# Two attention layers, token mixing and a routed mixture of experts

A Trainium2 kernel in raw Bass, and a series of changes to it. Each change is traced through the code, then its result is given.

Five engine queues run side by side and are ordered only by counting semaphores. The first attention layer works in 22 tiles of up to 96 queries, for which PE issues maximum scores, exponent scores and value sums with a fixed `LEAD` between the first two, and a token-mixing stage and a second attention layer over all 2048 keys follow. The eight banks of `ps` are shared by all stages, and `XT`, `QA`, `KA` and `ring` are reused from stage to stage. In the expert stage PE issues 24 units through `gate_up` into banks 0 to 3, the scalar engine applies `Silu` to the gate bank, and `hidden_units` on the vector engine multiplies the result by the up bank. The semaphores `g_made`, `u_made`, `silu_ready` and `gu_ready` carry only counts, so a count stands for a unit as long as units are issued in index order.

## The inputs

The reference program's inputs, by name, type and shape:

~~~text
L0_attn_x: float32 [1, 2048, 128]
L0_attn_w_qkv: float32 [384, 128]
L0_attn_w_out: float32 [128, 128]
L0_attn_gamma: float32 [128]
L0_attn_beta: float32 [128]
L0_ffn_W_r: float32 [128, 128]
L0_ffn_W_k: float32 [128, 128]
L0_ffn_W_v: float32 [128, 128]
L0_ffn_mu_r: float32 [128]
L0_ffn_mu_k: float32 [128]
L1_attn_Wq: float32 [128, 128]
L1_attn_Wk: float32 [128, 128]
L1_attn_Wv: float32 [128, 128]
L1_attn_Wp: float32 [128, 128]
L1_attn_bp: float32 [128]
L1_ffn_router_w: float32 [16, 128]
L1_ffn_correction_bias: float32 [16]
L1_ffn_gate_w: float32 [16, 128, 32]
L1_ffn_up_w: float32 [16, 128, 32]
L1_ffn_down_w: float32 [16, 32, 128]
L1_ffn_shared_gate_w: float32 [256, 128]
L1_ffn_shared_up_w: float32 [256, 128]
L1_ffn_shared_down_w: float32 [128, 256]
~~~

## The kernel

This version passes the check below. Parts that the changes do not touch are left out, as marked.

~~~python
from contextlib import ExitStack
import concourse.bass as bass
import numpy as np
from concourse import mybir
F32 = mybir.dt.float32
BF16 = mybir.dt.bfloat16
U32 = mybir.dt.uint32
ALU = mybir.AluOpType
ACT = mybir.ActivationFunctionType
AX = mybir.AxisListType
P = 128
T, C = 2048, 128
NT = T // P
H, HD = 16, 8
PAD = 16
CHUNK = 512
NC = T // CHUNK
TPC = CHUNK // P
EPS = 1e-5
HIGH, MID, LOW = range(3)
PAIRS = [(HIGH, HIGH), (HIGH, MID), (HIGH, LOW), (MID, HIGH), (MID, MID), (LOW, HIGH)]
RUNS = [[(0, 3, HIGH, 0), (3, 2, MID, 0), (5, 1, LOW, 0)], [(0, 3, HIGH, 1), (3, 2, HIGH, 1), (5, 1, HIGH, 0)]]
ROW_BIAS = HD * len(PAIRS)
ROW_MAX = ROW_BIAS + 3
ROW_PAD = ROW_MAX + 3
KR = 96
WK = PAD + T + PAD
HALF = 16
QB = P - 2 * HALF
NB = -(-T // QB)
G = 4
HG = H // G
VC = HD + 1
SECOND_HALF = (PAD + T // 2 - P) // QB + 1
ADD_LAG, STAT_LAG, NORM_LAG, TURN_LAG, KEEP_LAG = 3, 6, 7, 10, 9
FIRST_UNIT = list(range(0, 32, 2)) + list(range(1, 32, 2))
MASKED = -1e30
A_BANKS = (0, 1, 7)
LAST_BANKS = (4, 5, 0, 1)
E, TOPK, EG, TOPG, HE, HS = 16, 4, 4, 2, 32, 256
MT_R = E * HE // P
MT_S = HS // P
MT = MT_R + MT_S
EARLY = 14
MT_ORDER = list(range(MT_R, MT)) + list(range(MT_R))
class Count:
    def __init__(self, eng, sem, base=0):
        self.eng, self.sem, self.n = eng, sem, base
    def up(self, ins):
        ins.then_inc(self.sem, 1)
        self.n = self.n + 1
    def settle(self):
        self.eng.wait_ge(self.sem, self.n)
def build(nc, a, out):
    ctx = ExitStack()
    with ctx:
        def sb(name, shape, dt=F32):
            return ctx.enter_context(nc.sbuf_tensor(name, shape, dt))
        def sem(name):
            return ctx.enter_context(nc.semaphore(name))
        QA = sb("QA", [P, H, T], BF16)
        KA = sb("KA", [P, H, WK], BF16)
        X = sb("X", [P, NT, C])
        big = sb("big", [P, G * T])
        OT = big[:, :].rearrange("p (g n) -> p g n", g=G)
        q_parts = big[:, 0:3 * T // 2].bitcast(BF16).rearrange("p (i n) -> p i n", i=3)
        k_parts = big[:, 3 * T // 2:3 * (T + WK) // 2].bitcast(BF16).rearrange("p (i n) -> p i n", i=3)
        V = sb("V", [P, NB, H, VC])
        V1 = V[:, 0:NT, :, :]
        ring = sb("ring", [P, 8 * CHUNK + 64])
        PR = ring[:, 0:8 * CHUNK].rearrange("p (b n) -> p b n", b=8)
        XT = ring[:, 0:WK]
        xhat = ring[:, WK:WK + 2 * CHUNK].rearrange("p (b t c) -> p b t c", b=2, t=TPC)
        resid = ring[:, WK + 2 * CHUNK:WK + 4 * CHUNK].rearrange("p (b n) -> p b n", b=2)
        masked = ring[0:QB, 4 * CHUNK:8 * CHUNK].rearrange("p (b h n) -> p b h n", b=G, h=HG)
        vflat = V[:, :, :, :].rearrange("p a b c -> p (a b c)")
# ... lines 77 to 83 left out
        GAMMA, BETA, MU_R, MU_K, OM_R, OM_K = (vecs[:, i:i + 1] for i in range(6))
# ... lines 85 to 107 left out
        upw = qaf[:, 512:1024]
        down = qaf[:, 1024:1536].rearrange("p (m c) -> p m c", m=MT_R)
        sgate = qaf[:, 1536:1792]
        sup = qaf[:, 1792:2048]
        sdown = qaf[:, 2048:2304].rearrange("p (m c) -> p m c", m=MT_S)
        router = qaf[:, 2304:2320]
        cbias = qaf[:, 2320:2336]
        spread = qaf[:, 2336:2336 + 256].bitcast(BF16).rearrange("p (m n) -> p m n", m=MT_R)
        combT = qaf[:, 2600:2600 + T // 2].bitcast(BF16)
        silu = qaf[:, 3700:3700 + 2 * CHUNK].rearrange("p (b n) -> p b n", b=2)
        hid = qaf[:, 4800:4800 + 3 * MT * CHUNK].rearrange("p (b m n) -> p b m n", b=3, m=MT)
        kaf = KA[:, :, :].rearrange("p h n -> p (h n)").bitcast(F32)
        rt = kaf[:, 0:16 * NT * E].rearrange("p (b t e) -> p b t e", b=16, t=NT)
        pre = kaf[:, 10 * NT * E:16 * NT * E].rearrange("p (b t e) -> p b t e", b=3, t=NT)
        combp = kaf[:, 16 * NT * E:16 * NT * E + NT * 24].bitcast(BF16).rearrange("p (t i) -> p t i", t=NT)
        ps = ctx.enter_context(nc.psum_tensor("ps", [P, 8, CHUNK], F32))
        q_kept = nc.dram_tensor("q_kept", [3, HD, H, T], BF16).ap()
        k_kept = nc.dram_tensor("k_kept", [3, HD, H, WK], BF16).ap()
# ... lines 126 to 142 left out
        L = range(2)
        qk_made = [sem(f"qk_made{n}") for n in L]
        high_ready = [sem(f"high_ready{n}") for n in L]
        resid_ready = [sem(f"resid_ready{n}") for n in L]
        mid_ready = [sem(f"mid_ready{n}") for n in L]
        low_ready = [sem(f"low_ready{n}") for n in L]
# ... lines 149 to 192 left out
        block = ctx.enter_context(nc.Block())
        def part(s, i, c):
            first = c * CHUNK + s * PAD
            return (q_parts, k_parts)[s][:, i, first:first + CHUNK]
        @block.sync
        def _(sp):
            def weight(dst, src, s=w_in):
                sp.dma_start(dst, src).then_inc(s, 16)
            sp.dma_start(X[:, 0:TPC, :], x_d[0]).then_inc(x_in[0], 16)
            weight(ident[:, :], a["ident"])
# ... lines 203 to 214 left out
            def operands(n):
# ... lines 216 to 246 left out
                for g in range(1, G):
                    for s in range(2):
                        kept, rows_of = (q_kept, QA) if s == 0 else (k_kept, KA)
                        heads = slice(g * HG, (g + 1) * HG)
                        for first, n_pairs, part_, step in RUNS[s]:
# ... lines 252 to 257 left out
                            dst = rows_of[rows, heads, :].rearrange("p h n -> p (h n)")
                            sp.dma_start(dst, src).then_inc(qk_in[n][g], 16)
            def load_pair(i, half_, heads, loaded):
                q_cols = slice(half_ * T // 2, (half_ + 1) * T // 2)
                k_cols = (slice(0, PAD + T // 2), slice(PAD + T // 2, WK))[half_]
                rows = slice(HD * i, HD * (i + 1))
                sp.dma_start(QA[rows, heads, q_cols], q_kept[PAIRS[i][0], :, heads, q_cols]).then_inc(loaded, 16)
                sp.dma_start(KA[rows, heads, k_cols], k_kept[PAIRS[i][1], :, heads, k_cols]).then_inc(loaded, 16)
# ... lines 266 to 283 left out
            sp.wait_ge(b_made[1], NC * G * NT * HG)
            for dst, name in ((gate, "gate"), (upw, "up"), (down, "down"), (sgate, "sgate"), (sup, "sup"),
                              (sdown, "sdown"), (router, "router"), (cbias, "cbias"), (spread, "spread")):
                sp.dma_start(dst, a[name]).then_inc(w_in, 16)
            for c in range(NC):
                sp.wait_ge(y_ready, c + 1)
# ... lines 290 to 292 left out
        def _(pe):
            def turn_xhat(n, c, banks):
                pe.wait_ge(xhat_ready[n], c + 1)
                if c >= 2:
                    pe.wait_ge(xt_ready[n], c - 1)
                for i in range(TPC):
                    mm = pe.transpose(ps[:, banks[c % 2], i * P:(i + 1) * P], xhat[:, c % 2, i, :], ident[:, :])
                mm.then_inc(turned[n], 1)
            def qk(n, c):
                pe.wait_ge(xt_ready[2 * n], c + 1)
                for s in range(2):
                    if c >= 1:
                        pe.wait_ge(resid_ready[n], 2 * (c - 1) + s + 1)
                        pe.wait_ge(high_ready[n], 2 * (c - 1) + s + 1)
                    pe.matmul(ps[:, 2 + s, :], wqkv[n][:, s * C:(s + 1) * C],
                              XT[:, PAD + c * CHUNK:PAD + (c + 1) * CHUNK], start=True, stop=True).then_inc(qk_made[n], 1)
            def values(n, blocks):
                for b in blocks:
                    k = b // 4
                    if b % 4 == 0 and k >= 2:
                        pe.wait_ge(v_ready[n], k - 1)
                    first = b * QB if n == 0 else PAD + b * P
                    nk = min(P, WK - first)
                    mm = pe.matmul(ps[0:nk, 4 + k % 2, (b % 4) * P:(b % 4 + 1) * P], XT[:, first:first + nk],
                                   wqkv[n][:, 2 * C:3 * C], start=True, stop=True)
                    if b % 4 == 3 or b == (NB if n == 0 else NT) - 1:
                        mm.then_inc(v_made[n], 1)
# ... lines 320 to 354 left out
            def a_scores(t, g):
                nq, k = min(QB, T - t * QB), HG * t + g
                nk = min(P, WK - t * QB)
                if g == 0 and t in (0, SECOND_HALF):
                    pe.wait_ge(qk_in[0][t // SECOND_HALF], 16 * 2 * len(PAIRS))
# ... lines 360 to 362 left out
                for hh in range(HG):
                    h = g * HG + hh
                    mm = pe.matmul(bank[:, hh, 0:nk], QA[0:KR, h, t * QB:t * QB + nq], KA[0:KR, h, t * QB:t * QB + nk],
                                   start=True, stop=True, skip_group_check=True)
                mm.then_inc(a_made[0], 1)
            def b_scores(t, g):
                nq, k = min(QB, T - t * QB), HG * t + g
                nk = min(P, WK - t * QB)
                if g == 0:
                    pe.wait_ge(mrow_in[0], 48 * (t + 1))
                if k >= 2:
                    pe.wait_ge(exp_done[0], k - 1)
                bank = ps[0:nk, 2 + g % 2, 0:HG * QB].rearrange("p (h n) -> p h n", h=HG)
                pe.matmul(bank, identb[:, 0:nk], maskB[:, :, :], start=True, stop=False, skip_group_check=True)
                for hh in range(HG):
                    h = g * HG + hh
                    mm = pe.matmul(bank[:, hh, 0:nq], KA[0:KR, h, t * QB:t * QB + nk], QA[0:KR, h, t * QB:t * QB + nq],
                                   start=False, stop=True, skip_group_check=True)
                mm.then_inc(b_made[0], 1)
            def sums(t, g):
                nq, k = min(QB, T - t * QB), HG * t + g
                nk = min(P, WK - t * QB)
                pe.wait_ge(exp_done[0], k + 1)
                if g == 0 and t >= 2:
                    pe.wait_ge(o_kept[0], t - 1)
                for hh in range(HG):
                    mm = pe.matmul(ps[32 * hh:32 * hh + VC, 4 + t % 2, g * QB:g * QB + nq], V[0:nk, t, g * HG + hh, :],
                                   PR[0:nk, g, hh * QB:hh * QB + nq], start=True, stop=True, skip_group_check=True)
                mm.then_inc(pv_done[0], 1)
            LEAD = 4
            for i in range(NB + LEAD + 1):
                for g in range(G):
                    if i < NB:
                        a_scores(i, g)
                    if g == 3 and 1 <= i <= NB:
                        pe.wait_ge(mparts_ready[0], i)
                        if i >= 2:
                            pe.wait_ge(mrow_ready[0], i - 1)
                        pe.transpose(ps[:, 6, :].bitcast(BF16)[0:48, 0:QB], mparts[0:QB, 0:48],
                                     identb[0:QB, 0:QB]).then_inc(mt_made[0], 1)
                    if LEAD <= i < NB + LEAD:
                        b_scores(i - LEAD, g)
                    k = HG * (i - LEAD) + g - 1
                    if 0 <= k < HG * NB:
                        sums(k // HG, k % HG)
            pe.wait_ge(o_kept[0], NB)
            def receptance_keys(c):
                pe.wait_ge(mixed, 2 * c + 1)
                if c == 0:
                    pe.wait_ge(x_ready[1], NT)
                else:
# ... lines 414 to 445 left out
            def a_tile(u, g, k, hh, qt, half_, q0):
                n = u * 32 + k
                if not isinstance(n, int) or n >= 2:
                    pe.wait_ge(a_read[1], n - 1)
                h = g * HG + hh
                for i in range(2):
                    k0 = PAD + half_ * 1024 + i * CHUNK
                    mm = pe.matmul(ps[:, 2 * (k % 2) + i, :], QA[0:KR, h, bass.ds(q0 + qt * P, P)],
                                   KA[0:KR, h, k0:k0 + CHUNK], start=True, stop=True)
                mm.then_inc(a_made[1], 1)
            def b_tile(u, g, kt, hh, q0, last):
                n = (u * NT + kt) * HG + hh
                if last and hh >= 2 and kt == 0:
                    pe.wait_ge(a_read[1], NC * G * 32)
                elif last and kt >= 1:
                    pe.wait_ge(exp_done[1], n - 3)
                elif not isinstance(n, int) or n >= 2:
                    pe.wait_ge(exp_done[1], n - 1)
                h = g * HG + hh
                bank = LAST_BANKS[hh] if last else 4 + hh % 2
                pe.matmul(ps[:, bank, :], KA[0:KR, h, PAD + kt * P:PAD + (kt + 1) * P],
                          QA[0:KR, h, bass.ds(q0, CHUNK)], start=True, stop=True).then_inc(b_made[1], 1)
            def sum_tile(u, g, kt):
                pe.wait_ge(exp_done[1], (u * NT + kt + 1) * HG)
                if kt == 0:
                    pe.wait_ge(o_kept[1], u + 1)
                for hh in range(HG):
                    mm = pe.matmul(ps[32 * hh:32 * hh + VC, 6, :], V1[:, kt, g * HG + hh, :],
                                   PR[:, (kt % 2) * HG + hh, :], start=(kt == 0), stop=(kt == NT - 1),
                                   skip_group_check=True)
                mm.then_inc(pv_done[1], 1)
            def turn_maxima(u):
                pe.wait_ge(mparts_ready[1], u + 1)
                if not isinstance(u, int) or u >= 1:
                    pe.wait_ge(mrow_ready[1], u)
                pe.transpose(ps[:, 7, :].bitcast(BF16)[:, 0:P], mparts[:, :], identb[:, :]).then_inc(mt_made[1], 1)
            A_ALL = [(hh, qt, hf) for hh in range(HG) for qt in range(4) for hf in range(2)]
            AHEAD, TURN_AT = 8, 13
# ... lines 484 to 486 left out
                def a_next(k):
                    s = AHEAD + k
                    g2 = g + 1 + s // 32
                    over = g2 >= G
                    if final and over:
                        return
                    a_tile(u + 1 + s // 32, g2 % G, s % 32, *A_ALL[s % 32], q0 + (CHUNK if over else 0))
# ... lines 494 to 536 left out
            sum_tile(NC * G - 1, G - 1, NT - 1)
            def gate_up(c, i):
                k, m = c * MT + i, MT_ORDER[i]
                cols = XT[:, PAD + c * CHUNK:PAD + (c + 1) * CHUNK]
                wg = gate[:, m * P:(m + 1) * P] if m < MT_R else sgate[:, (m - MT_R) * P:(m - MT_R + 1) * P]
                wu = upw[:, m * P:(m + 1) * P] if m < MT_R else sup[:, (m - MT_R) * P:(m - MT_R + 1) * P]
                if k >= 2:
                    pe.wait_ge(silu_ready, k - 1)
                pe.matmul(ps[:, k % 2, :], wg, cols, start=True, stop=True).then_inc(g_made, 1)
                if k >= 2:
                    pe.wait_ge(gu_ready, k - 1)
                pe.matmul(ps[:, 2 + k % 2, :], wu, cols, start=True, stop=True).then_inc(u_made, 1)
            def comb_rows(c, m):
                k = c * MT_R + m
                if k >= 2:
                    pe.wait_ge(hid_ready, k - 1)
                pe.matmul(ps[:, 4 + 2 * (k % 2), :], spread[:, m, :], combT[:, c * CHUNK:(c + 1) * CHUNK],
                          start=True, stop=True).then_inc(cb_made, 1)
            def down_proj(c):
                pe.wait_ge(hid_ready, (c + 1) * MT_R)
                if c >= 2:
                    pe.wait_ge(y_ready, c - 1)
                for i in range(TPC):
                    for m in range(MT):
                        wd = down[:, m, :] if m < MT_R else sdown[:, m - MT_R, :]
                        mm = pe.matmul(ps[:, 5 + 2 * (c % 2), i * P:(i + 1) * P], hid[:, c % 3, m, i * P:(i + 1) * P],
                                       wd, start=(m == 0), stop=(m == MT - 1))
                    if i == TPC - 1:
                        mm.then_inc(down_made, 1)
                    if c + 1 < NC:
                        comb_rows(c + 1, i)
            def logits(tiles):
                for j in tiles:
                    mm = pe.matmul(ps[:, 5, j * E:(j + 1) * E], XT[:, PAD + j * P:PAD + (j + 1) * P], router,
                                   start=True, stop=True)
                mm.then_inc(logits_made, 1)
            pe.wait_ge(o_kept[1], NC * G + 1)
            for j in range(NT + TURN_LAG - TPC):
                project(1, j)
                if j >= TURN_LAG and (j - TURN_LAG) % TPC == 0:
                    turn_xhat(3, (j - TURN_LAG) // TPC, (6, 7))
            pe.wait_ge(w_in, 16 * 12)
            pe.wait_ge(x_ready[3], NT)
            pe.wait_ge(xt_ready[3], NC - 1)
            logits(range(NT - TPC))
            turn_xhat(3, NC - 1, (6, 7))
            pe.wait_ge(xt_ready[3], NC)
            logits(range(NT - TPC, NT))
            for k in range(EARLY):
                gate_up(k // MT, k % MT)
            pe.wait_ge(comb_ready, 1)
            for j in range(NT):
                bank = ps[:, 6 + j // 8, :].bitcast(BF16)
                mm = pe.transpose(bank[0:48, j % 8 * P:(j % 8 + 1) * P], combp[:, j, :], identb[:, :])
            mm.then_inc(comb_turned, 1)
            pe.wait_ge(combT_ready, 2)
            for m in range(MT_R):
                comb_rows(0, m)
                k = EARLY + m
                gate_up(k // MT, k % MT)
            for c in range(NC):
                down_proj(c)
                if c == 0:
                    for i in range(MT):
                        gate_up(3, i)
        @block.scalar
        def _(act):
            def keep_xt(n, c, banks):
                act.wait_ge(turned[n], c + 1)
                dst = XT[:, PAD + c * CHUNK:PAD + (c + 1) * CHUNK]
                src = ps[:, banks[c % 2], :]
                if n == 0:
                    act.activation(dst, src, ACT.Identity, bias=BETA, scale=GAMMA).then_inc(xt_ready[n], 1)
                else:
                    act.activation(dst, src, ACT.Copy).then_inc(xt_ready[n], 1)
            def normalise(n, c):
                act.wait_ge(rstd_ready[n], c + 1)
                if c >= 2:
                    act.wait_ge(turned[n], c - 1)
                for i in range(TPC):
                    t = c * TPC + i
                    ins = act.activation(xhat[:, c % 2, i, :], X[:, t, :], ACT.Identity, bias=shift[:, t:t + 1],
                                         scale=rs[:, t:t + 1])
                ins.then_inc(xhat_ready[n], 1)
            def high_part(n, c, s):
                act.wait_ge(qk_made[n], 2 * c + s + 1)
                act.activation(part(s, HIGH, c), ps[:, 2 + s, :], ACT.Copy)\
                   .then_inc(high_ready[n], 1)
            def mid_part(n, c, s):
                act.wait_ge(resid_ready[n], 2 * c + s + 1)
                act.activation(part(s, MID, c), resid[:, s, :], ACT.Copy)\
                   .then_inc(mid_ready[n], 1)
            def split_parts(n, c):
                high_part(n, c, 0)
                high_part(n, c, 1)
                mid_part(n, c, 0)
                mid_part(n, c, 1)
            def keep_values(n, k):
                blocks = NB if n == 0 else NT
                act.wait_ge(v_made[n], k + 1)
                n4 = min(4, blocks - 4 * k)
                for b in range(4 * k, 4 * k + n4):
                    nk = min(P, WK - b * QB) if n == 0 else P
                    ins = act.activation(V[0:nk, b, :, 0:HD],
                                         ps[0:nk, 4 + k % 2, b % 4 * P:(b % 4 + 1) * P].rearrange("p (h d) -> p h d", h=H),
                                         ACT.Copy)
                ins.then_inc(v_ready[n], 1)
            act.wait_ge(w_in, 16 * 3)
            keep_xt(0, 0, (0, 1))
            keep_xt(0, 1, (0, 1))
            for c in range(NC):
                high_part(0, c, 0)
                high_part(0, c, 1)
                if c + 2 < NC:
                    keep_xt(0, c + 2, (0, 1))
                mid_part(0, c, 0)
                mid_part(0, c, 1)
            for k in range(-(-NB // 4)):
                keep_values(0, k)
            act.wait_ge(v_made[0], -(-NB // 4))
            act.wait_ge(low_ready[0], 2 * NC)
            act.wait_ge(parts_kept[0], 2 * NC * 16)
            def exps(t, g):
                act.wait_ge(b_made[0], t * HG + g + 1)
                if not isinstance(t, int) or t >= 1:
                    act.wait_ge(pv_done[0], t * HG + g - HG + 1)
                act.activation(PR[:, g, 0:HG * QB], ps[:, 2 + g % 2, 0:HG * QB], ACT.Exp, scale=HD ** -0.5)\
                   .then_inc(exp_done[0], 1)
            def keep_sums(t, par, nq=QB):
                act.wait_ge(pv_done[0], (t + 1) * HG)
                act.activation(OT[:, :, bass.ds(t * QB, nq)],
                               ps[:, 4 + par, 0:G * QB].rearrange("p (g n) -> p g n", g=G)[:, :, 0:nq],
                               ACT.Copy).then_inc(o_kept[0], 1)
# ... lines 670 to 684 left out
            def turn_back(n, j):
                act.wait_ge(on_turned[n], j + 1)
                if j >= 2:
                    act.wait_ge(proj_made[n], j - 1)
                act.activation(OnT[:, j % 2, :], ps[:, 2 + j % 2, 0:P], ACT.Copy).then_inc(ont_ready[n], 1)
            def gates(c):
                act.wait_ge(rk_made, 2 * c + 1)
                if c >= 1:
                    act.wait_ge(x_ready[2], c)
                act.activation(mix[:, 4, :], ps[:, 0, :], ACT.Sigmoid).then_inc(sig_ready, 1)
                act.wait_ge(rk_made, 2 * c + 2)
                if c >= 1:
                    act.wait_ge(kact_ready, c)
                act.activation(mix[:, 2, :], ps[:, 1, :], ACT.Relu).then_inc(relu_ready, 1)
# ... lines 699 to 722 left out
            def exp_round(r, first=False, last=False):
                for b in range(8):
                    act.wait_ge(b_made[1], r * 8 + b + 1)
                    if b % 4 == 0 and not first:
                        act.wait_ge(pv_done[1], r * 2 + b // 4 - 1)
                    bank = LAST_BANKS[b % HG] if last else 4 + b % 2
                    act.activation(PR[:, b, :], ps[:, bank, :], ACT.Exp, scale=HD ** 0.5)\
                       .then_inc(exp_done[1], 1)
# ... lines 731 to 743 left out
            act.activation(rt[:, 0, :, :], ps[:, 5, 0:NT * E].rearrange("p (t e) -> p t e", t=NT), ACT.Sigmoid)\
               .then_inc(scores_ready, 1)
            for k in range(NC * MT):
                act.wait_ge(g_made, k + 1)
                if k >= 2:
                    act.wait_ge(gu_ready, k - 1)
                act.activation(silu[:, k % 2, :], ps[:, k % 2, :], ACT.Silu).then_inc(silu_ready, 1)
                if k == EARLY - 1:
                    act.wait_ge(comb_turned, 1)
                    act.wait_ge(zeroed[1], 1)
# ... lines 754 to 757 left out
        def _(v):
# ... lines 759 to 769 left out
                        chain.up(ins)
                ins.then_inc(stats_ready[n], 1)
                v.wait_ge(stats_ready[n], c + 1)
                chain.settle()
            def normalise(n, c):
                v.wait_ge(rstd_ready[n], c + 1)
                if c >= 2:
                    v.wait_ge(turned[n], c - 1)
                for i in range(TPC):
                    t = c * TPC + i
                    ins = v.tensor_scalar(xhat[:, c % 2, i, :], X[:, t, :], mv[:, t, 0:1], rs[:, t:t + 1],
                                          ALU.subtract, ALU.mult)
                    if i < TPC - 1:
                        chain.up(ins)
                ins.then_inc(xhat_ready[n], 1)
            def left_by_high(n, c):
                for s in range(2):
                    k = 2 * c + s
                    v.wait_ge(high_ready[n], k + 1)
                    if c >= 1:
                        v.wait_ge(low_ready[n], k - 1)
                    v.tensor_tensor(resid[:, s, :], ps[:, 2 + s, :], part(s, HIGH, c), ALU.subtract).then_inc(resid_ready[n], 1)
            def left_by_mid(n, c):
                for s in range(2):
                    v.wait_ge(mid_ready[n], 2 * c + s + 1)
                    v.tensor_tensor(part(s, LOW, c), resid[:, s, :], part(s, MID, c), ALU.subtract)\
                     .then_inc(low_ready[n], 1)
            chain.up(v.memset(mparts[:, :], 0.0))
            for c in range(NC):
                v.wait_ge(x_in[c], 16)
                stat(0, c)
            v.wait_ge(w_in, 48)
            v.tensor_scalar(vecs[:, 4:6], vecs[:, 2:4], -1.0, 1.0, ALU.mult, ALU.add).then_inc(om_ready, 1)
            def norm_and_stream(c):
                normalise(0, c)
                v.wait_ge(xhat_ready[0], c + 1)
                chain.settle()
                for i in range(TPC):
                    t = c * TPC + i
                    ins = v.tensor_scalar(X[:, t, :], X[:, t, :], tmp4[:, 1, t:t + 1], tmp4[:, 2, t:t + 1],
                                          ALU.mult, ALU.add)
                    if i < TPC - 1:
                        chain.up(ins)
                ins.then_inc(resid_in_x, 1)
# ... lines 814 to 822 left out
            def maxima(t, t3, copy=True):
                for g in range(G):
                    bank = ps[0:QB, A_BANKS[(t3 * G + g) % 3], :]
                    v.wait_ge(a_made[0], t * G + g + 1)
                    for hh in range(HG):
                        h = g * HG + hh
                        ins = v.tensor_tensor_reduce(masked[:, g, hh, :], bank[:, hh * P:(hh + 1) * P], maskA[:, :],
                                                     1.0, -3e38, ALU.add, ALU.max, block_max[:, t3, h:h + 1])
                    ins.then_inc(a_read[0], 1)
                    if g == 3 and copy:
                        keep_row(t - 1)
            def keep_row(t):
                v.wait_ge(mt_made[0], t + 1)
                if not isinstance(t, int) or t >= 1:
                    v.wait_ge(mrow_in[0], t * 48)
                v.tensor_copy(mrow[:, 0:QB], ps[:, 6, :].bitcast(BF16)[0:48, 0:QB]).then_inc(mrow_ready[0], 1)
# ... lines 839 to 842 left out
            def inverse_sums(n, j):
                v.wait_ge(o_turned[n], j + 1)
                bank = ps[:, j % 2, :].rearrange("p (h n) -> p h n", h=H)
                chain.up(v.reciprocal(rz[:, j % 2, :], bank[:, :, HD]))
            def normed(n, j):
                bank = ps[:, j % 2, :].rearrange("p (h n) -> p h n", h=H)
                chain.settle()
                if j >= 2:
                    v.wait_ge(on_turned[n], j - 1)
                v.tensor_tensor(On[:, j % 2, :].rearrange("p (h d) -> p h d", h=H), bank[:, :, 0:HD],
                                rz[:, j % 2, :].unsqueeze(2).to_broadcast([P, H, HD]), ALU.mult).then_inc(on_ready[n], 1)
            def add_proj(n, j):
                v.wait_ge(proj_made[n], j + 1)
                v.tensor_tensor(X[:, j, :], ps[:, 4 + j % 2, 0:P], X[:, j, :], ALU.add).then_inc(x_ready[2 * n + 1], 1)
            v.wait_ge(pv_done[0], HG * NB)
            chain.up(v.memset(XT[:, 0:PAD], 0.0))
# ... lines 859 to 867 left out
            def mix_tokens(c):
# ... lines 869 to 871 left out
                for s, (mu, om) in enumerate(((MU_R, OM_R), (MU_K, OM_K))):
# ... lines 873 to 876 left out
                    v.scalar_tensor_tensor(out=mix[:, s, :], in0=cur, scalar=mu, in1=mix[:, 5, :],
                                           op0=ALU.mult, op1=ALU.add).then_inc(mixed, 1)
                    v.wait_ge(mixed, 2 * c + s + 1)
            def gate_values(c):
                v.wait_ge(sig_ready, c + 1)
                v.wait_ge(vm_made, c + 1)
                chain.up(v.tensor_tensor(mix[:, 5, :], ps[:, 4, :], mix[:, 4, :], ALU.mult))
                chain.settle()
                xc = X[:, c * TPC:(c + 1) * TPC, :].rearrange("p t c -> p (t c)")
                v.tensor_tensor(xc, mix[:, 5, :], xc, ALU.add).then_inc(x_ready[2], 1)
                v.wait_ge(x_ready[2], c + 1)
            v.wait_ge(om_ready, 1)
# ... lines 889 to 906 left out
            def reduce_tiles(u, par, tiles):
                for k in tiles:
                    v.wait_ge(a_made[1], u * 32 + k + 1)
                    v.tensor_reduce(rawmax[:, par, k:k + 1], ps[:, 2 * (k % 2):2 * (k % 2) + 2, :], AX.XY, ALU.max)\
                     .then_inc(a_read[1], 1)
            def unit_maxima(u, par):
                v.wait_ge(a_read[1], u * 32 + 32)
                halves = rawmax[:, par, :].rearrange("p (a b) -> p a b", b=2)
                v.tensor_reduce(rowmax[:, :], halves, AX.X, ALU.max).then_inc(rowmax_ready, 1)
            def keep_rows(u):
                v.wait_ge(mt_made[1], u + 1)
                if not isinstance(u, int) or u >= 1:
                    v.wait_ge(mrow_in[1], 16 * HG * u)
                v.tensor_copy(mrow[:, :], ps[:, 7, :].bitcast(BF16)[0:48, 0:P]).then_inc(mrow_ready[1], 1)
            def keep_unit(u, g, q0):
                v.wait_ge(pv_done[1], u * NT + NT)
                v.tensor_copy(OT[:, g, bass.ds(q0, CHUNK)], ps[:, 6, :]).then_inc(o_kept[1], 1)
            def reduce_unit(u, g, more=8):
                reduce_tiles(u + 1, (g + 1) % 2, range(10, 32))
                unit_maxima(u + 1, (g + 1) % 2)
                reduce_tiles(u + 2, g % 2, range(0, min(4, more)))
                keep_rows(u + 1)
                reduce_tiles(u + 2, g % 2, range(min(4, more), more))
# ... lines 930 to 960 left out
            v.memset(combT.bitcast(U32), 0).then_inc(zeroed[1], 1)
            chain.up(v.memset(pre[:, :, :, :], 0.0))
            v.wait_ge(scores_ready, 1)
            v.wait_ge(w_in, 16 * 12)
            S, SB, TOP, CMP, MASK, SEL, W, TMP = (rt[:, i] for i in range(8))
            TOP8 = TOP[:, :, 0:8]
            gv = lambda x: x.rearrange("p t (g e) -> p (t g) e", g=EG)
            GS = rt[:, 8].rearrange("p t e -> p (t e)")
            def do(ins):
                chain.up(ins)
                chain.settle()
            def small(i):
                return GS[:, 64 * i:64 * (i + 1)]
            do(v.tensor_tensor(SB, S, cbias.unsqueeze(1).to_broadcast([P, NT, E]), ALU.add))
            sb4 = gv(SB)
            t9 = rt[:, 9].rearrange("p t e -> p (t e)")
# ... lines 977 to 985 left out
            do(v.tensor_tensor(small(1), small(1), small(2), ALU.max))
            do(v.tensor_tensor(small(3), small(0), small(1), ALU.add))
            hidden = Count(v, gu_ready)
            def hidden_units():
                k = hidden.n
                c, m = k // MT, MT_ORDER[k % MT]
                v.wait_ge(silu_ready, k + 1)
                v.wait_ge(u_made, k + 1)
                if c >= 3 and k % MT == 0:
                    v.wait_ge(down_made, c - 2)
                hidden.up(v.tensor_tensor(hid[:, c % 3, m, :], ps[:, 2 + k % 2, :], silu[:, k % 2, :], ALU.mult))
            def add_experts(c):
                v.wait_ge(down_made, c + 1)
                xc = X[:, c * TPC:(c + 1) * TPC, :].rearrange("p t c -> p (t c)")
                v.tensor_tensor(xc, ps[:, 5 + 2 * (c % 2), :], xc, ALU.add).then_inc(y_ready, 1)
            def wins(score, n, won, cmp):
                do(v.memset(won, 0.0))
                for d in range(1, n):
                    c = cmp[:, :, 0:n - d]
                    do(v.tensor_tensor(c, score[:, :, 0:n - d], score[:, :, d:n], ALU.is_ge))
                    chain.up(v.tensor_tensor(won[:, :, 0:n - d], won[:, :, 0:n - d], c, ALU.add))
                    chain.settle()
                    chain.up(v.scalar_tensor_tensor(out=won[:, :, d:n], in0=won[:, :, d:n], scalar=1.0, in1=c,
                                                    op0=ALU.add, op1=ALU.subtract))
                    hidden_units()
                    chain.settle()
# ... lines 1012 to 1017 left out
            do(v.tensor_copy(gv(MASK), chosen))
            do(v.tensor_tensor(TMP, SB, MASK, ALU.mult))
            do(v.tensor_scalar(CMP, MASK, 1.0, 3e38, ALU.subtract, ALU.mult))
            do(v.tensor_tensor(TMP, TMP, CMP, ALU.add))
            for t in range(NT):
                chain.up(v.max(TOP8[:, t, :], TMP[:, t, :]))
                if t % 4 == 3:
                    hidden_units()
            chain.settle()
            kth = TOP8[:, :, TOPK - 1:TOPK].to_broadcast([P, NT, E])
            chain.up(v.tensor_tensor(SEL, TMP, kth, ALU.is_gt))
            chain.up(v.tensor_tensor(pre[:, 0, :, E:], TMP, kth, ALU.is_equal))
            hidden_units()
            chain.settle()
            wanted = small(0)[:, 0:NT]
            chain.up(v.tensor_reduce(wanted, SEL, AX.X, ALU.add))
            chain.up(v.tensor_tensor(pre[:, 1, :, E:], pre[:, 0, :, E:], pre[:, 0, :, E - 1:2 * E - 1], ALU.add))
            hidden_units()
            chain.settle()
            chain.up(v.tensor_scalar(wanted, wanted, -1.0, float(TOPK), ALU.mult, ALU.add))
            for d, src, dst in ((2, 1, 2), (4, 2, 1), (8, 1, 2)):
                chain.up(v.tensor_tensor(pre[:, dst, :, E:], pre[:, src, :, E:], pre[:, src, :, E - d:2 * E - d], ALU.add))
                hidden_units()
                chain.settle()
            do(v.tensor_tensor(CMP, pre[:, 2, :, E:], wanted.unsqueeze(2).to_broadcast([P, NT, E]), ALU.is_le))
            do(v.tensor_tensor(CMP, CMP, pre[:, 0, :, E:], ALU.mult))
            do(v.tensor_tensor(SEL, SEL, CMP, ALU.add))
            do(v.tensor_tensor(W, S, SEL, ALU.mult))
            sm = small(0)[:, 0:NT]
            do(v.tensor_reduce(sm, W, AX.X, ALU.add))
            do(v.tensor_scalar(sm, sm, 1e-20, None, ALU.add))
            do(v.reciprocal(small(1)[:, 0:NT], sm))
            do(v.tensor_tensor(W, W, small(1)[:, 0:NT].unsqueeze(2).to_broadcast([P, NT, E]), ALU.mult))
            cp = combp.rearrange("p t (i e) -> p i t e", i=3)
            do(v.tensor_copy(cp[:, HIGH], W))
            do(v.tensor_tensor(TMP, W, cp[:, HIGH], ALU.subtract))
            do(v.tensor_copy(cp[:, MID], TMP))
            v.tensor_tensor(cp[:, LOW], TMP, cp[:, MID], ALU.subtract).then_inc(comb_ready, 1)
            def weight_units(c, beside=0):
                for i in range(MT_R):
                    v.wait_ge(cb_made, c * MT_R + i + 1)
                    v.wait_ge(gu_ready, c * MT + MT_S + i + 1)
                    h = hid[:, c % 3, i, :]
                    v.tensor_tensor(h, ps[:, 4 + 2 * (i % 2), :], h, ALU.mult).then_inc(hid_ready, 1)
                    if i < beside:
                        hidden_units()
            while hidden.n < EARLY:
                hidden_units()
            weight_units(0, MT_R)
            for c in range(NC):
                if c + 1 < NC:
                    weight_units(c + 1)
                add_experts(c)
                if c == 0:
                    for i in range(MT):
                        hidden_units()
        @block.gpsimd
        def _(g_):
            chain = Count(g_, pool)
            def do(ins):
                chain.up(ins)
                chain.settle()
            def rstd(n, c):
                g_.wait_ge(stats_ready[n], c + 1)
                t = slice(c * TPC, (c + 1) * TPC)
                if n:
                    chain.up(g_.tensor_scalar(tmp4[:, 1, t], mv[:, t, 0], -1.0, None, ALU.mult))
                    do(g_.tensor_scalar(tmp4[:, 0, t], mv[:, t, 1], EPS, None, ALU.add))
                    do(g_.tensor_tensor(rs[:, t], tmp4[:, 0, t], half[:, :], ALU.pow))
                    g_.tensor_tensor(shift[:, t], tmp4[:, 1, t], rs[:, t], ALU.mult).then_inc(rstd_ready[n], 1)
                    return
                do(g_.tensor_scalar(tmp4[:, 0, t], mv[:, t, 1], EPS, None, ALU.add))
                do(g_.tensor_tensor(rs1[:, t], tmp4[:, 0, t], half[:, :], ALU.pow))
                do(g_.tensor_tensor(tmp4[:, 0, t], mv[:, t, 1], rs1[:, t], ALU.mult))
                do(g_.tensor_tensor(tmp4[:, 0, t], tmp4[:, 0, t], rs1[:, t], ALU.mult))
                do(g_.tensor_scalar(tmp4[:, 0, t], tmp4[:, 0, t], EPS, None, ALU.add))
                do(g_.tensor_tensor(tmp4[:, 2, t], tmp4[:, 0, t], half[:, :], ALU.pow))
                do(g_.tensor_tensor(rs[:, t], tmp4[:, 2, t], rs1[:, t], ALU.mult))
                do(g_.tensor_scalar(tmp4[:, 1, t], rs1[:, t], 1.0, None, ALU.add))
                do(g_.tensor_tensor(tmp4[:, 2, t], mv[:, t, 0], rs1[:, t], ALU.mult))
                g_.tensor_scalar(tmp4[:, 2, t], tmp4[:, 2, t], -1.0, None, ALU.mult).then_inc(rstd_ready[n], 1)
# ... lines 1099 to 1107 left out
            def split_maxima(n, u, base, top):
# ... lines 1109 to 1114 left out
                else:
                    view = mparts[:, 0:48].rearrange("p (h i q) -> p i h q", h=HG, i=3)
                    g_.wait_ge(rowmax_ready, u + 1)
                do(g_.tensor_tensor(minus, zero, top, ALU.subtract))
                if not isinstance(u, int) or u >= 1:
                    g_.wait_ge(mt_made[n], u)
                if n == 1:
                    minus, left, zero = (x.rearrange("p (h q) -> p h q", h=HG) for x in (minus, left, zero))
                do(g_.tensor_tensor(view[:, HIGH], minus, zero, ALU.add))
                do(g_.tensor_tensor(left, minus, view[:, HIGH], ALU.subtract))
                g_.tensor_tensor(view[:, MID], left, zero, ALU.add).then_inc(mid_max[n], 1)
                g_.wait_ge(mid_max[n], u + 1)
                g_.tensor_tensor(view[:, LOW], left, view[:, MID], ALU.subtract).then_inc(mparts_ready[n], 1)
            do(g_.memset(zero16[:, :], 0.0))
            base = chain.n
# ... lines 1130 to 1141 left out
            g_.wait_ge(w2_in, 16 * 8)
            g_.tensor_tensor(X[:, :, :], X[:, :, :], bp[:, :].unsqueeze(1).to_broadcast([P, NT, C]), ALU.add)\
              .then_inc(bp_added, 1)
            base = chain.n
# ... lines 1146 to 1152 left out
def parts_of(x):
    bf = mybir.dt.np(BF16)
    left, got = np.asarray(x, np.float64), []
    for _ in range(3):
        p = left.astype(np.float32).astype(bf)
        got.append(p)
        left = left - p.astype(np.float64)
    return np.stack(got)
def constants():
# ... lines 1162 to 1179 left out
    k["kbias1"] = bias
    spread = np.zeros((P, MT_R, P), np.float32)
    for i in range(3):
        for e in range(E):
# ... lines 1184 to 1186 left out
def kernel(**inputs):
# ... lines 1188 to 1212 left out
    for name, v in arrays.items():
        v = _np.ascontiguousarray(v)
        given[f"in_{name}"] = v
        aps[name] = nc.dram_tensor(f"in_{name}", v.shape, _mybir.dt.from_np(v.dtype), kind="ExternalInput").ap()
    out = nc.dram_tensor("out", (T, C), _mybir.dt.from_np(_np.dtype("float32")), kind="ExternalOutput").ap()
# ... lines 1218 to 1221 left out
~~~

## The check

Each version is built for the chip and then run in the instruction-level simulator with its race detector on. The run must end, and the outputs must be finite and agree with the reference within bounds. A version can fail by a data race (a PSUM bank conflict among them), a semaphore race, a deadlock, NaN or inf, wrong values, a read of memory that it has not written, or a refusal by the build. The simulator fills memory that was never written with NaN and refuses most reads of bytes that still belong to an earlier tile.

## Change 1, to the kernel above

~~~diff
--- before.py
+++ after.py
@@ -579,10 +579,12 @@
             pe.wait_ge(x_ready[3], NT)
             pe.wait_ge(xt_ready[3], NC - 1)
             logits(range(NT - TPC))
+            gate_up(0, 0)
+            gate_up(0, 1)
             turn_xhat(3, NC - 1, (6, 7))
             pe.wait_ge(xt_ready[3], NC)
             logits(range(NT - TPC, NT))
-            for k in range(EARLY):
+            for k in range(2, EARLY):
                 gate_up(k // MT, k % MT)
             pe.wait_ge(comb_ready, 1)
             for j in range(NT):
~~~

The change issues `gate_up(0, 0)` and `gate_up(0, 1)` before the last chunk's `turn_xhat`, and starts the later loop over `EARLY` at 2. Two things are to be checked: whether banks 0 to 3 of `ps` have been fully read by the projection stage when these two calls write them, and whether the chunk 0 columns of `XT` and the expert weights are complete by then.

`add_proj(1, j)` raises `x_ready[3]` once per tile, after `proj_made[1]` has reached `j + 1`. `pe.wait_ge(x_ready[3], NT)` therefore stands for sixteen finished projections. Tile 15 gets there through `normed`, which reads bank 1 and raises `on_ready[1]`, and `turn_back`, which reads bank 3 and raises `ont_ready[1]`. Their waits on `on_turned[n]` and `proj_made[n]` before rewriting `On` and `OnT` show that the transposes and projections consume those tiles. Tile 14 empties banks 0 and 2 the same way. Both calls follow this wait, so the four banks have been read.

Units 0 and 1 read `XT[:, 16:528]`, `sgate` and `sup`. `xt_ready[3]` at `NC - 1` counts three `keep_xt` chunks, the same ones that `logits(range(NT - TPC))` reads. `w_in` at 192 covers the three early transfers and the nine expert tensors.

With `k` below 2 neither call waits on the scalar engine. `turn_xhat` then writes bank 7 and `logits` bank 5, and `range(2, EARLY)` continues with 2 to 13, so each unit is issued once.

Verdict: it passes the check.

Result: the version passed the check.

## Change 2, to the kernel above

This one passes the check and is taken as given; a later change starts from it.

~~~diff
--- before.py
+++ after.py
@@ -41,8 +41,8 @@
 MT_R = E * HE // P
 MT_S = HS // P
 MT = MT_R + MT_S
+MT_ORDER = list(range(MT_R, MT)) + list(range(MT_R))
 EARLY = 14
-MT_ORDER = list(range(MT_R, MT)) + list(range(MT_R))
 class Count:
     def __init__(self, eng, sem, base=0):
         self.eng, self.sem, self.n = eng, sem, base
@@ -389,7 +389,7 @@
                     mm = pe.matmul(ps[32 * hh:32 * hh + VC, 4 + t % 2, g * QB:g * QB + nq], V[0:nk, t, g * HG + hh, :],
                                    PR[0:nk, g, hh * QB:hh * QB + nq], start=True, stop=True, skip_group_check=True)
                 mm.then_inc(pv_done[0], 1)
-            LEAD = 4
+            LEAD = 3
             for i in range(NB + LEAD + 1):
                 for g in range(G):
                     if i < NB:
@@ -589,11 +589,13 @@
                 bank = ps[:, 6 + j // 8, :].bitcast(BF16)
                 mm = pe.transpose(bank[0:48, j % 8 * P:(j % 8 + 1) * P], combp[:, j, :], identb[:, :])
             mm.then_inc(comb_turned, 1)
+            gate_up(EARLY // MT, EARLY % MT)
             pe.wait_ge(combT_ready, 2)
             for m in range(MT_R):
                 comb_rows(0, m)
-                k = EARLY + m
-                gate_up(k // MT, k % MT)
+                k = EARLY + 1 + m
+                if k < 3 * MT:
+                    gate_up(k // MT, k % MT)
             for c in range(NC):
                 down_proj(c)
                 if c == 0:
@@ -638,7 +640,8 @@
                 for b in range(4 * k, 4 * k + n4):
                     nk = min(P, WK - b * QB) if n == 0 else P
                     ins = act.activation(V[0:nk, b, :, 0:HD],
-                                         ps[0:nk, 4 + k % 2, b % 4 * P:(b % 4 + 1) * P].rearrange("p (h d) -> p h d", h=H),
+                                         ps[0:nk, 4 + k % 2, b % 4 * P:(b % 4 + 1) * P]
+                                         .rearrange("p (h d) -> p h d", h=H),
                                          ACT.Copy)
                 ins.then_inc(v_ready[n], 1)
             act.wait_ge(w_in, 16 * 3)
@@ -788,7 +791,8 @@
                     v.wait_ge(high_ready[n], k + 1)
                     if c >= 1:
                         v.wait_ge(low_ready[n], k - 1)
-                    v.tensor_tensor(resid[:, s, :], ps[:, 2 + s, :], part(s, HIGH, c), ALU.subtract).then_inc(resid_ready[n], 1)
+                    v.tensor_tensor(resid[:, s, :], ps[:, 2 + s, :], part(s, HIGH, c), ALU.subtract)\
+                     .then_inc(resid_ready[n], 1)
             def left_by_mid(n, c):
                 for s in range(2):
                     v.wait_ge(mid_ready[n], 2 * c + s + 1)
@@ -1036,7 +1040,8 @@
             chain.settle()
             chain.up(v.tensor_scalar(wanted, wanted, -1.0, float(TOPK), ALU.mult, ALU.add))
             for d, src, dst in ((2, 1, 2), (4, 2, 1), (8, 1, 2)):
-                chain.up(v.tensor_tensor(pre[:, dst, :, E:], pre[:, src, :, E:], pre[:, src, :, E - d:2 * E - d], ALU.add))
+                chain.up(v.tensor_tensor(pre[:, dst, :, E:], pre[:, src, :, E:], pre[:, src, :, E - d:2 * E - d],
+                                         ALU.add))
                 hidden_units()
                 chain.settle()
             do(v.tensor_tensor(CMP, pre[:, 2, :, E:], wanted.unsqueeze(2).to_broadcast([P, NT, E]), ALU.is_le))
@@ -1059,11 +1064,11 @@
                     v.wait_ge(gu_ready, c * MT + MT_S + i + 1)
                     h = hid[:, c % 3, i, :]
                     v.tensor_tensor(h, ps[:, 4 + 2 * (i % 2), :], h, ALU.mult).then_inc(hid_ready, 1)
-                    if i < beside:
+                    if hidden.n < beside:
                         hidden_units()
-            while hidden.n < EARLY:
+            while hidden.n < EARLY + 1:
                 hidden_units()
-            weight_units(0, MT_R)
+            weight_units(0, 3 * MT)
             for c in range(NC):
                 if c + 1 < NC:
                     weight_units(c + 1)
~~~

## Change 3, on top of change 1

~~~diff
--- before.py
+++ after.py
@@ -591,6 +591,7 @@
                 bank = ps[:, 6 + j // 8, :].bitcast(BF16)
                 mm = pe.transpose(bank[0:48, j % 8 * P:(j % 8 + 1) * P], combp[:, j, :], identb[:, :])
             mm.then_inc(comb_turned, 1)
+            gate_up(EARLY // MT, EARLY % MT)
             pe.wait_ge(combT_ready, 2)
             for m in range(MT_R):
                 comb_rows(0, m)
~~~

The change adds a call of `gate_up` for unit `EARLY` between the `comb_turned` increment and the `combT_ready` wait. Two things are to be checked: whether each unit index reaches `gate_up` exactly once, so that the `g_made` and `u_made` counts name the unit their waiters read, and whether the `silu_ready` and `gu_ready` waits protect every bank of `ps` that `gate_up` writes.

`EARLY` is 14, so the added call is `gate_up(2, 2)`, unit 14. In the version it starts from, units 0 to 13 have already been issued, and the loop over `m` sets `k = EARLY + m`, which is 14 at `m` = 0. Unit 14 therefore reaches `gate_up` twice. The repeat makes `g_made` 16, the count that the scalar engine takes for unit 15.

Unit 14 writes banks 0 and 2. Both calls ask for `silu_ready` and `gu_ready` at 13, which say that unit 12 has been read. The first call raises `g_made` to 15 and releases the `Silu` of iteration 14, which reads `ps[:, 0, :]` and raises `silu_ready` to 15 at its end.

Between the two calls stand the `combT_ready` wait and `comb_rows(0, 0)`, whose `k` of 0 skips `hid_ready`. The scalar engine's waits for the `combT` work belong to iteration 13, before that `Silu`. The repeated gate matmul can thus write bank 0 while the `Silu` reads it. Bank 2 is exposed likewise against `hidden_units`, but the gate matmul is issued first.

Verdict: it fails with a data race.

Result: the version failed with a data race.

~~~text
PsumBankConflict: PSUM bank conflict (core 0): PE WRITE(ps) and the earlier Activation READ(ps) both use PSUM bank 0, partitions 0-31, and nothing orders them: the earlier instruction is Activation instruction #1326 and engine PE is only synchronized with Activation instructions through #1325. Two engines may not access one 2048-byte PSUM bank within the same 32-partition quadrant at the same time, reads included and whether or not their bytes overlap (here partitions 0-127 on Activation and 0-127 on PE): the bank is one single-ported RAM per partition and the hardware does not arbitrate. On trn2 the NEFF runs to completion and NRT reports TRAINIUM_NC_ERROR_TYPE_PSUM_COLLISION (NRT_EXEC_COMPLETED_WITH_ERR, code 1004), a colliding read can return corrupted data and a colliding Activation or DVE write is mostly dropped; measured for every pairing of a PE write, an Activation read or write and a DVE read or write in one block, clean across quadrants and across banks. Order the two with a semaphore wait, or put them on different banks. (neuron-cc's scheduler fences such pairs, in a pass concourse does not run; Tile serializes the accesses to each PSUM bank.)
[cut]
~~~

## Change 4, on top of change 2

~~~diff
--- before.py
+++ after.py
@@ -579,6 +579,8 @@
             pe.wait_ge(x_ready[3], NT)
             pe.wait_ge(xt_ready[3], NC - 1)
             logits(range(NT - TPC))
+            gate_up(0, 0)
+            gate_up(0, 1)
             turn_xhat(3, NC - 1, (6, 7))
             pe.wait_ge(xt_ready[3], NC)
             logits(range(NT - TPC, NT))
@@ -589,7 +591,6 @@
                 bank = ps[:, 6 + j // 8, :].bitcast(BF16)
                 mm = pe.transpose(bank[0:48, j % 8 * P:(j % 8 + 1) * P], combp[:, j, :], identb[:, :])
             mm.then_inc(comb_turned, 1)
-            gate_up(EARLY // MT, EARLY % MT)
             pe.wait_ge(combT_ready, 2)
             for m in range(MT_R):
                 comb_rows(0, m)
~~~

The change adds `gate_up(0, 0)` and `gate_up(0, 1)` before the last chunk's `turn_xhat` and removes the `gate_up` call for unit `EARLY` ahead of the `combT_ready` wait. Two things are to be checked: whether the calls of `gate_up` issue every unit exactly once in the order of `hidden_units`, and whether each write to banks 0 to 3 of `ps` follows the last read of their previous contents.

The loop `for k in range(EARLY):` is untouched by this diff and still issues units 0 to 13. The two added calls stand before it, so units 0 and 1 are issued twice. After the removed call the loop over `m` still uses `EARLY + 1 + m`, giving 15 to 17, so unit 14 is issued nowhere. PE makes 2 + 14 + 3 + 6 = 25 calls against the 24 units of `hidden_units`.

The early `gate_up(0, 0)` writes bank 0 and raises `g_made` to 1. Scalar iteration 0 waits for exactly that count and then reads `ps[:, 0, :]` in its `Silu`. The repeat in the loop has `k` = 0, so `if k >= 2` skips `silu_ready` and it writes bank 0 straight after the last `logits`. No wait orders that write and the `Silu` read.

Both calls write equal values, yet the Trainium skill's page "PSUM — Partial Sum Buffer" makes any two engines on one bank and quadrant at once a collision. The missing unit 14 is a second fault, met later because iteration 0 comes first.

Verdict: it fails with a data race.

Result: the version failed with a data race.

~~~text
PsumBankConflict: PSUM bank conflict (core 0): Activation READ(ps) and the earlier PE WRITE(ps) both use PSUM bank 0, partitions 0-31, and nothing orders them: the earlier instruction is PE instruction #4621 and engine Activation is only synchronized with PE instructions through #4620. Two engines may not access one 2048-byte PSUM bank within the same 32-partition quadrant at the same time, reads included and whether or not their bytes overlap (here partitions 0-127 on PE and 0-127 on Activation): the bank is one single-ported RAM per partition and the hardware does not arbitrate. On trn2 the NEFF runs to completion and NRT reports TRAINIUM_NC_ERROR_TYPE_PSUM_COLLISION (NRT_EXEC_COMPLETED_WITH_ERR, code 1004), a colliding read can return corrupted data and a colliding Activation or DVE write is mostly dropped; measured for every pairing of a PE write, an Activation read or write and a DVE read or write in one block, clean across quadrants and across banks. Order the two with a semaphore wait, or put them on different banks. (neuron-cc's scheduler fences such pairs, in a pass concourse does not run; Tile serializes the accesses to each PSUM bank.)
[cut]
~~~
